# A change to a kernel

A Trainium2 kernel in Tile for eight cores. Each change is traced through the code before it is run; then its result is given, and at the end why.

## The inputs

From the reference program:

~~~python
kernel_name = 'mk_xattn_ffn_d1_seqx_r4_23e59d'
~~~

The reference program's inputs, by name, type and shape, before any split over the cores:

~~~text
x: bfloat16 [8, 256, 256]
ctx_768: bfloat16 [8, 256, 192]
L0_xattn_Wq: bfloat16 [256, 256]
L0_xattn_Wk: bfloat16 [256, 192]
L0_xattn_Wv: bfloat16 [256, 192]
L0_xattn_Wo: bfloat16 [256, 256]
L0_xattn_bo: bfloat16 [256]
L0_ffn_gw: bfloat16 [256, 32]
L0_ffn_gb: bfloat16 [32]
L0_ffn_w1: bfloat16 [32, 256, 128]
L0_ffn_b1: bfloat16 [32, 128]
L0_ffn_w3: bfloat16 [32, 256, 128]
L0_ffn_b3: bfloat16 [32, 128]
L0_ffn_w2: bfloat16 [32, 128, 256]
L0_ffn_b2: bfloat16 [32, 256]
L0_ffn_sw1: bfloat16 [256, 256]
L0_ffn_sb1: bfloat16 [256]
L0_ffn_sw3: bfloat16 [256, 256]
L0_ffn_sb3: bfloat16 [256]
L0_ffn_sw2: bfloat16 [256, 256]
L0_ffn_sb2: bfloat16 [256]
~~~

## The kernel

This version passes the check below.

~~~python
from contextlib import ExitStack
import concourse.bass as bass
from concourse import mybir
from concourse.libnrt import PhysicalAddress
from concourse.masks import make_identity
from concourse.replica_groups import get_dma_mask_from_physical, logical_to_physical_core_id
F32 = mybir.dt.float32
BF = mybir.dt.bfloat16
ALU = mybir.AluOpType
ACT = mybir.ActivationFunctionType
AX = mybir.AxisListType
MEM = bass.MemoryType
ET = mybir.EngineType
def input_shard_spec():
    ax = ("core_a", "core_b", "hbm")
    return {"x": (ax, None, None), "ctx_768": (ax, None, None)}
def kernel(tc, ins, outs):
    nc = tc.nc
    out = outs[0]
    E, NH, T, D, C, I = 32, 4, 2, 256, 192, 128
    LAG = 16
    WARM0 = 12
    with ExitStack() as es:
        cp = es.enter_context(tc.tile_pool(name="const", bufs=1))
        wk = es.enter_context(tc.tile_pool(name="work", bufs=2))
        sp_ = es.enter_context(tc.tile_pool(name="sp", bufs=6))
        gp = es.enter_context(tc.tile_pool(name="gp", bufs=LAG + 4))
        dram = es.enter_context(tc.tile_pool(name="dram", bufs=1, space=MEM.DRAM))
        ps = es.enter_context(tc.tile_pool(name="ps", bufs=7, space=MEM.PSUM))
        yp = es.enter_context(tc.tile_pool(name="yp", bufs=1, space=MEM.PSUM))
        x_sb = cp.tile([128, T, D], BF, name="x_sb")
        ctx_sb = cp.tile([128, T, C], BF, name="ctx_sb")
        wq_sb = cp.tile([128, 2, D], BF, name="wq_sb")
        wk_sb = cp.tile([128, 2, C], BF, name="wk_sb")
        wv_sb = cp.tile([128, 2, C], BF, name="wv_sb")
        wo_sb = cp.tile([128, 2, D], BF, name="wo_sb")
        bo_sb = cp.tile([128, D], BF, name="bo_sb")
        gb_sb = cp.tile([128, E], BF, name="gb_sb")
        gw_sb = cp.tile([128, 2, E], BF, name="gw_sb")
        bstack = cp.tile([128, I], BF, name="bstack")
        b2_sb = cp.tile([128, D], BF, name="b2_sb")
        sw1_sb = cp.tile([128, 2, D], BF, name="sw1_sb")
        sw3_sb = cp.tile([128, 2, D], BF, name="sw3_sb")
        sw2_sb = cp.tile([128, 2, D], BF, name="sw2_sb")
        w1_sb = cp.tile([128, E, 2, I], BF, name="w1_sb")
        w3_sb = cp.tile([128, E, 2, I], BF, name="w3_sb")
        w2_sb = cp.tile([128, E, D], BF, name="w2_sb")
        ident = cp.tile([128, 128], BF, name="ident")
        warm = cp.tile([128, 512], BF, name="warm")
        every = [cp.tile([128, 8, D], BF, name=f"every{t}") for t in range(T)]
        mine = [cp.tile([128, D], BF, name=f"mine{t}") for t in range(T)]
        nc.sync.dma_start(out=x_sb[:], in_=ins["x"].rearrange("b (t p) d -> p (b t) d", p=128))
        nc.scalar.dma_start(out=ctx_sb[:], in_=ins["ctx_768"].rearrange("b (t p) d -> p (b t) d", p=128))
        nc.sync.dma_start(out=wq_sb[:], in_=ins["L0_xattn_Wq"].rearrange("(t p) d -> p t d", p=128))
        nc.scalar.dma_start(out=wk_sb[:], in_=ins["L0_xattn_Wk"].rearrange("(t p) d -> p t d", p=128))
        nc.sync.dma_start(out=wv_sb[:], in_=ins["L0_xattn_Wv"].rearrange("(t p) d -> p t d", p=128))
        nc.sync.dma_start(out=wo_sb[:], in_=ins["L0_xattn_Wo"].rearrange("(t p) d -> p t d", p=128))
        nc.vector.memset(warm[:], 0.0)
        make_identity(nc, ident[:])
        mpad = cp.tile([128, T, 128], BF, name="mpad")
        nc.vector.memset(mpad[:], 0.0)
        epst = cp.tile([128, 1], F32, name="epst")
        nc.vector.memset(epst[:], 1e-5)
        qpad = cp.tile([128, NH, D], BF, name="qpad")
        nc.vector.memset(qpad[:], 0.0)
        ones64 = cp.tile([128, 64], BF, name="ones64")
        nc.vector.memset(ones64[:], 1.0)
        negsel = cp.tile([128, NH, 128], BF, name="negsel")
        nc.gpsimd.memset(negsel[:], 0.0)
        nc.gpsimd.affine_select(out=negsel[:], in_=negsel[:], compare_op=ALU.not_equal, fill=-1.0,
                                base=0, pattern=[[-1, NH], [0, 128]], channel_multiplier=1)
        nc.gpsimd.memset(bstack[:], 0.0)
        nc.gpsimd.memset(b2_sb[:], 0.0)
        nc.gpsimd.dma_start(out=bo_sb[:], in_=ins["L0_xattn_bo"][None, :].to_broadcast([128, D]))
        nc.gpsimd.dma_start(out=gw_sb[:], in_=ins["L0_ffn_gw"].rearrange("(p k) e -> p k e", k=2))
        nc.gpsimd.dma_start(out=gb_sb[:], in_=ins["L0_ffn_gb"][None, :].to_broadcast([128, E]))
        nc.gpsimd.dma_start(out=bstack[0:32, :], in_=ins["L0_ffn_b1"][:, :])
        nc.gpsimd.dma_start(out=bstack[32:64, :], in_=ins["L0_ffn_b3"][:, :])
        nc.gpsimd.dma_start(out=bstack[64:66, :], in_=ins["L0_ffn_sb1"].rearrange("(a i) -> a i", a=2))
        nc.gpsimd.dma_start(out=bstack[66:68, :], in_=ins["L0_ffn_sb3"].rearrange("(a i) -> a i", a=2))
        cwpad = cp.tile([128, T, 128], BF, name="cwpad")
        nc.gpsimd.memset(cwpad[:], 0.0)
        nc.gpsimd.memset(cwpad[:, :, 32:33], 1.0)
        nc.gpsimd.dma_start(out=b2_sb[0:32, :], in_=ins["L0_ffn_b2"][:, :])
        nc.gpsimd.dma_start(out=b2_sb[32:33, :], in_=ins["L0_ffn_sb2"][None, :])
        for t in range(T):
            nc.gpsimd.memset(every[t][:], 0.0)
        nc.sync.dma_start(out=sw1_sb[:], in_=ins["L0_ffn_sw1"].rearrange("(p k) f -> p k f", k=2))
        nc.sync.dma_start(out=sw3_sb[:], in_=ins["L0_ffn_sw3"].rearrange("(p k) f -> p k f", k=2))
        CH = 4
        for e0 in range(0, E, CH):
            sl = slice(e0, e0 + CH)
            nc.sync.dma_start(out=w1_sb[:, sl], in_=ins["L0_ffn_w1"][sl].rearrange("e (p k) i -> p e k i", k=2))
            nc.sync.dma_start(out=w3_sb[:, sl], in_=ins["L0_ffn_w3"][sl].rearrange("e (p k) i -> p e k i", k=2))
        nc.sync.dma_start(out=sw2_sb[:], in_=ins["L0_ffn_sw2"].rearrange("(j p) f -> p j f", p=128))
        for e0 in range(0, E, CH):
            sl = slice(e0, e0 + CH)
            nc.sync.dma_start(out=w2_sb[:, sl], in_=ins["L0_ffn_w2"][sl].rearrange("e i d -> i e d"))
        cc = es.enter_context(tc.collective(replica_groups=[list(range(8))],
                                            shared_outs=[e[:] for e in every], sems=2))
        es.enter_context(tc.manual_schedule(engines={ET.PE, ET.Activation, ET.DVE}))
        nc.scalar.preload_act_table_set("natural_log_exp_and_others")
        def bank(shape, dt=F32):
            return ps.tile(shape, dt, name="bank", tag="bank")
        y = yp.tile([128, T, D], F32, name="y")
        def warmup(n, cols=512):
            for _ in range(n):
                nc.tensor.matmul(y[:].rearrange("p t d -> p (t d)")[:, 0:cols], lhsT=warm[:, 0:128], rhs=warm[:, 0:cols],
                                 start=True, stop=True)
        def copy(eng, dst, src):
            if eng == "act":
                nc.scalar.copy(dst, src)
            else:
                nc.vector.tensor_copy(dst, src)
        def tr(srcs):
            n = srcs[0].shape[-1]
            b = bank([128, len(srcs), 128], BF)
            for i, s in enumerate(srcs):
                nc.tensor.transpose(b[0:n, i, :], s, ident[:])
            return b[0:n]
        def mm(o, l, r, start=True, stop=True, skip=False):
            nc.tensor.matmul(o, lhsT=l, rhs=r, start=start, stop=stop, skip_group_check=skip)
        f2 = lambda ap: ap.rearrange("p t q -> p (t q)")
        warmup(WARM0)
        xn = cp.tile([128, T, D], BF, name="xn")
        st = cp.tile([128, T, 6], F32, name="st")
        mv = cp.tile([128, T, 2], F32, name="mv")
        lg1 = cp.tile([128, T], F32, name="lg1")
        rs1 = cp.tile([128, T], F32, name="rs1")
        for t in range(T):
            nc.vector.bn_stats(out=st[:, t], in_=x_sb[:, t])
        for t in range(T):
            nc.vector.bn_aggr(out=mv[:, t], in_=st[:, t])
        nc.scalar.activation(lg1[:], mv[:, :, 1], ACT.Ln, bias=epst[:, 0:1], scale=1.0)
        nc.scalar.activation(rs1[:], lg1[:], ACT.Exp, scale=-0.5)
        ctxT = cp.tile([96, 2, T, 128], BF, name="ctxT")
        wqT = cp.tile([128, 2, 2, 128], BF, name="wqT")
        wkT = cp.tile([96, 2, 2, 128], BF, name="wkT")
        wvT = cp.tile([96, 2, 2, 128], BF, name="wvT")
        woT = cp.tile([128, 2, 2, 128], BF, name="woT")
        xnT = cp.tile([128, 2, T, 128], BF, name="xnT")
        fl = lambda tl: tl[:].rearrange("p c t q -> p (c t) q")
        b = tr([ctx_sb[:, t, c * 96:(c + 1) * 96] for c in range(2) for t in range(T)])
        copy("dve", fl(ctxT), b)
        b = tr([wq_sb[:, o, d * 128:(d + 1) * 128] for d in range(2) for o in range(2)])
        copy("act", fl(wqT), b)
        b = tr([wk_sb[:, o, c * 96:(c + 1) * 96] for c in range(2) for o in range(2)])
        copy("act", fl(wkT), b)
        for t in range(T):
            nc.vector.tensor_scalar(out=xn[:, t], in0=x_sb[:, t], scalar1=mv[:, t, 0:1], scalar2=rs1[:, t:t + 1],
                                    op0=ALU.subtract, op1=ALU.mult)
        kT = cp.tile([128, 2, 256], BF, name="kT")
        b = tr([xn[:, t, d * 128:(d + 1) * 128] for d in range(2) for t in range(T)])
        copy("dve", fl(xnT), b)
        bk = bank([128, 2, 256])
        for o in range(2):
            for c in range(2):
                mm(bk[:, o], wkT[:, c, o], f2(ctxT[:, c]), c == 0, c == 1)
        copy("act", kT[:], bk[:])
        for o in range(2):
            b = bank([128, 256])
            for c in range(2):
                mm(b[:], wqT[:, c, o], f2(xnT[:, c]), c == 0, c == 1)
            copy("dve", qpad[0:64, 2 * o], b[0:64])
            copy("act", qpad[64:128, 2 * o + 1], b[64:128])
        mT = cp.tile([128, T, 128], BF, name="mT")
        sb_ = {}
        for t in range(T):
            for pr in range(2):
                b = bank([128, 2, 256])
                for hh in range(2):
                    mm(b[:, hh], qpad[:, 2 * pr + hh, t * 128:(t + 1) * 128], kT[:, pr])
                sb_[t, pr] = b
        b = tr([wv_sb[:, o, c * 96:(c + 1) * 96] for c in range(2) for o in range(2)])
        copy("act", fl(wvT), b)
        for pr in range(2):
            nc.vector.tensor_reduce(out=mpad[:, 0, 2 * pr:2 * pr + 2], in_=sb_[0, pr][:], axis=AX.X, op=ALU.max)
        v_sb = cp.tile([128, T, D], BF, name="v_sb")
        bv = bank([128, 2, 256])
        for t in range(T):
            for c in range(2):
                mm(bv[:, t], ctxT[:, c, t], f2(wvT[:, c]), c == 0, c == 1)
        copy("act", v_sb[:], bv[:])
        P_sb = cp.tile([128, T, T, NH, 128], BF, name="P_sb")
        def st_scores(t, kt):
            b = bank([128, NH, 128])
            for h in range(NH):
                mm(b[:, h], kT[:, h // 2, kt * 128:(kt + 1) * 128], qpad[:, h, t * 128:(t + 1) * 128],
                   h == 0, False, True)
            return b
        def st_shift(b, t):
            for h in range(NH):
                mm(b[:, h], negsel[:, h], mT[:, t], False, h == NH - 1, True)
        def exp_(b, t, kt):
            nc.scalar.activation(P_sb[:, t, kt], b[:], ACT.Exp, scale=0.125)
        stb = {}
        for kt in range(2):
            stb[0, kt] = st_scores(0, kt)
        b = tr([mpad[:, 0]])
        copy("act", mT[:, 0:1], b)
        for kt in range(2):
            st_shift(stb[0, kt], 0)
            exp_(stb[0, kt], 0, kt)
        for pr in range(2):
            nc.vector.tensor_reduce(out=mpad[:, 1, 2 * pr:2 * pr + 2], in_=sb_[1, pr][:], axis=AX.X, op=ALU.max)
        for kt in range(2):
            stb[1, kt] = st_scores(1, kt)
        b = tr([mpad[:, 1]])
        copy("act", mT[:, 1:2], b)
        for kt in range(2):
            st_shift(stb[1, kt], 1)
        xb = cp.tile([128, T, D], F32, name="xb")
        for t in range(T):
            nc.gpsimd.tensor_tensor(out=xb[:, t], in0=x_sb[:, t], in1=bo_sb[:], op=ALU.add)
        oT = cp.tile([128, 2, T, 128], BF, name="oT")
        x1 = cp.tile([128, T, D], F32, name="x1")
        xn2 = cp.tile([128, T, D], BF, name="xn2")
        xn2T = cp.tile([128, 2, T, 128], BF, name="xn2T")
        lgs = cp.tile([128, T, E], F32, name="lgs")
        biasT = cp.tile([128, 68], F32, name="biasT")
        st2 = cp.tile([128, T, 6], F32, name="st2")
        mv2 = cp.tile([128, T, 2], F32, name="mv2")
        lg2 = cp.tile([128, T], F32, name="lg2")
        rs2 = cp.tile([128, T], F32, name="rs2")
        lden = [cp.tile([128, 2, 128], F32, name=f"lden{t}") for t in range(T)]
        rden = [cp.tile([128, 2, 128], F32, name=f"rden{t}") for t in range(T)]
        bo_, bd_, bp_ = {}, {}, {}
        def den_av(t):
            bd_[t] = bank([128, 2, 128])
            bo_[t] = bank([128, 2, 128])
            for which in range(2):
                for pr in range(2):
                    for kt in range(2):
                        for hh in range(2):
                            h = 2 * pr + hh
                            hs = slice(hh * 64, hh * 64 + 64)
                            dst = (bd_ if which == 0 else bo_)[t]
                            w = ones64[:] if which == 0 else v_sb[:, kt, h * 64:(h + 1) * 64]
                            mm(dst[hs, pr], w, P_sb[:, t, kt, h], kt == 0, kt == 1)
        def recip(t):
            nc.scalar.activation(lden[t][:], bd_[t][:], ACT.Ln)
            nc.scalar.activation(rden[t][:], lden[t][:], ACT.Exp, scale=-1.0)
        def norm_o(t):
            nc.vector.tensor_tensor(out=oT[:, :, t], in0=bo_[t][:], in1=rden[t][:], op=ALU.mult)
        def proj(t):
            bp_[t] = bank([128, D])
            for c in range(2):
                mm(bp_[t][:], oT[:, c, t], f2(woT[:, c]), c == 0, c == 1)
        def resid_stats(t):
            nc.vector.tensor_tensor(out=x1[:, t], in0=bp_[t][:], in1=xb[:, t], op=ALU.add)
            nc.vector.bn_stats(out=st2[:, t], in_=x1[:, t])
            nc.vector.bn_aggr(out=mv2[:, t], in_=st2[:, t])
        def rstd(t):
            nc.scalar.activation(lg2[:, t:t + 1], mv2[:, t, 1:2], ACT.Ln, bias=epst[:, 0:1], scale=1.0)
            nc.scalar.activation(rs2[:, t:t + 1], lg2[:, t:t + 1], ACT.Exp, scale=-0.5)
        def norm2(t):
            nc.vector.tensor_scalar(out=xn2[:, t], in0=x1[:, t], scalar1=mv2[:, t, 0:1], scalar2=rs2[:, t:t + 1],
                                    op0=ALU.subtract, op1=ALU.mult)
        def tr2(t, eng):
            b = tr([xn2[:, t].rearrange("p (d k) -> p k d", k=2)[:, k] for k in range(2)])
            copy(eng, xn2T[:, :, t], b)
        def gate_mm(t):
            b = bank([128, E])
            for k in range(2):
                mm(b[:], xn2T[:, k, t], gw_sb[:, k], k == 0, k == 1)
            return b
        def gate_add(t, b):
            nc.vector.tensor_tensor(out=lgs[:, t], in0=b[:], in1=gb_sb[:], op=ALU.add)
        den_av(0)
        for kt in range(2):
            exp_(stb[1, kt], 1, kt)
        recip(0)
        norm_o(0)
        b = tr([wo_sb[:, o, d * 128:(d + 1) * 128] for d in range(2) for o in range(2)])
        copy("dve", fl(woT), b)
        b = tr([bstack[:]])
        copy("dve", biasT[:, None, :], b[:, :, 0:68])
        den_av(1)
        proj(0)
        recip(1)
        resid_stats(0)
        rstd(0)
        norm_o(1)
        proj(1)
        norm2(0)
        tr2(0, "act")
        resid_stats(1)
        rstd(1)
        g0 = gate_mm(0)
        norm2(1)
        gate_add(0, g0)
        tr2(1, "act")
        g1 = gate_mm(1)
        gate_add(1, g1)
        xr = [f2(xn2T[:, k]) for k in range(2)]
        n = E + 2
        gt = {}
        hb = {}
        def stage1_mm(i):
            if i < 2:
                w1 = [sw1_sb[:, k, i * 128:(i + 1) * 128] for k in range(2)]
                w3 = [sw3_sb[:, k, i * 128:(i + 1) * 128] for k in range(2)]
            else:
                w1 = [w1_sb[:, i - 2, k] for k in range(2)]
                w3 = [w3_sb[:, i - 2, k] for k in range(2)]
            h1 = bank([128, 256])
            h3 = bank([128, 256])
            for k in range(2):
                mm(h1[:], w1[k], xr[k], k == 0, k == 1)
            for k in range(2):
                mm(h3[:], w3[k], xr[k], k == 0, k == 1)
            hb[i] = (h1, h3)
        def stage1_el(i):
            bc1, bc3 = (64 + i, 66 + i) if i < 2 else (i - 2, 30 + i)
            h1, h3 = hb.pop(i)
            s = sp_.tile([128, 256], BF, name="s")
            nc.scalar.activation(s[:], h1[:], ACT.Silu, bias=biasT[:, bc1:bc1 + 1])
            g = gp.tile([128, 256], BF, name="g")
            nc.vector.scalar_tensor_tensor(out=g[:], in0=h3[:], scalar=biasT[:, bc3:bc3 + 1], in1=s[:],
                                           op0=ALU.add, op1=ALU.mult)
            gt[i] = g
        g2s = {}
        def gated(i):
            g = gt.pop(i)
            if i >= 2:
                g2 = g2p.tile([128, 256], BF, name=f"g2_{i}")
                nc.vector.tensor_tensor(out=g2[:], in0=g[:], in1=cwb[(i - 2) // 8][:, (i - 2) % 8], op=ALU.mult)
                g = g2
            g2s[i] = g
        def stage2(i, t, last):
            w2 = sw2_sb[:, i] if i < 2 else w2_sb[:, i - 2]
            mm(y[:, t], g2s[i][:, t * 128:(t + 1) * 128], w2, False, last, True)
        g2p = es.enter_context(tc.tile_pool(name="g2p", bufs=1))
        cwT = cp.tile([128, T, 128], BF, name="cwT")
        cwb = [cp.tile([128, 8, T * 128], BF, name=f"cwb{i}") for i in range(4)]
        mx = wk.tile([128, T], F32, name="mx")
        nc.vector.tensor_reduce(out=mx[:], in_=lgs[:], axis=AX.X, op=ALU.max)
        ls = wk.tile([128, T, E], F32, name="ls")
        nc.vector.tensor_tensor(out=ls[:], in0=lgs[:], in1=mx[:, :, None].to_broadcast([128, T, E]), op=ALU.subtract)
        pe_ = wk.tile([128, T, E], F32, name="pe_")
        nc.scalar.activation(pe_[:], ls[:], ACT.Exp)
        nc.scalar.preload_act_table_set("silu_and_others")
        for i in range(3):
            stage1_mm(i)
        sm = wk.tile([128, T], F32, name="sm")
        rsm = wk.tile([128, T], F32, name="rsm")
        sc = wk.tile([128, T, E], F32, name="sc")
        G = T * 8
        s4 = sc[:].rearrange("p t (g j two) -> p (t g) j two", j=2, two=2)
        pmx = wk.tile([128, G, 2], F32, name="pmx")
        pmn = wk.tile([128, G, 2], F32, name="pmn")
        prs = wk.tile([128, G, 3], F32, name="prs")
        gs = wk.tile([128, T, 8], F32, name="gs")
        g8 = wk.tile([128, T, 8], F32, name="g8")
        keep = wk.tile([128, T, 8], F32, name="keep")
        msk = wk.tile([128, T, E], F32, name="msk")
        e8 = wk.tile([128, T, 8], F32, name="e8")
        sel = wk.tile([128, T, E], F32, name="sel")
        V = nc.vector
        V.tensor_reduce(out=sm[:], in_=pe_[:], axis=AX.X, op=ALU.add)
        V.reciprocal(rsm[:], sm[:])
        V.tensor_tensor(out=sc[:], in0=pe_[:], in1=rsm[:, :, None].to_broadcast([128, T, E]), op=ALU.mult)
        V.tensor_tensor(out=pmx[:], in0=s4[:, :, :, 0], in1=s4[:, :, :, 1], op=ALU.max)
        V.tensor_tensor(out=pmn[:], in0=s4[:, :, :, 0], in1=s4[:, :, :, 1], op=ALU.min)
        V.tensor_tensor(out=prs[:, :, 2], in0=pmx[:, :, 0], in1=pmx[:, :, 1], op=ALU.add)
        V.tensor_tensor(out=prs[:, :, 0:2], in0=pmx[:], in1=pmn[:], op=ALU.add)
        V.tensor_reduce(out=gs[:].rearrange("p t g -> p (t g)"), in_=prs[:], axis=AX.X, op=ALU.max)
        for t in range(T):
            V.max(out=g8[:, t], in_=gs[:, t])
        V.tensor_tensor(out=keep[:], in0=gs[:], in1=g8[:, :, 3:4].to_broadcast([128, T, 8]), op=ALU.is_ge)
        V.tensor_tensor(out=msk[:].rearrange("p t (g j) -> p (t g) j", j=4),
                        in0=sc[:].rearrange("p t (g j) -> p (t g) j", j=4),
                        in1=keep[:].rearrange("p t g -> p (t g)")[:, :, None].to_broadcast([128, G, 4]), op=ALU.mult)
        for t in range(T):
            V.max(out=e8[:, t], in_=msk[:, t])
        V.tensor_tensor(out=sel[:], in0=msk[:], in1=e8[:, :, 3:4].to_broadcast([128, T, E]), op=ALU.is_ge)
        V.tensor_tensor(out=cwpad[:, :, 0:E], in0=msk[:], in1=sel[:], op=ALU.mult)
        for i in range(3):
            stage1_el(i)
        for i in range(3, 5):
            stage1_mm(i)
            stage1_el(i)
        b = tr([cwpad[:, t] for t in range(T)])
        copy("dve", cwT[:], b)
        cw_d = dram.tile([E, T * 128], BF, name="cw_d")
        nc.gpsimd.dma_start(out=cw_d[:], in_=cwT[0:E].rearrange("p t q -> p (t q)"))
        for i in range(4):
            nc.gpsimd.dma_start(out=cwb[i][:].rearrange("p e q -> p (e q)"),
                                in_=cw_d[8 * i:8 * i + 8, :].rearrange("e q -> (e q)")[None, :].to_broadcast([128, 8 * 256]))
        for t in range(T):
            mm(y[:, t], cwT[:, t], b2_sb[:], t == 0, False, True)
        for i in range(5, n):
            stage1_mm(i)
            stage1_el(i)
            j = i - LAG
            if j >= 0:
                gated(j)
                stage2(j, 0, False)
        y1 = 0
        for j in range(n - LAG, n):
            gated(j)
            stage2(j, 0, j == n - 1)
            stage2(y1, 1, False)
            y1 += 1
        while y1 < n:
            stage2(y1, 1, y1 == n - 1)
            y1 += 1
        def finish(t):
            nc.vector.tensor_tensor(out=mine[t][:], in0=y[:, t], in1=x1[:, t], op=ALU.add)
            recv = cc.sems[t]
            for arm in tc.SwitchCoreId([ET.Pool], n=128):
                me = arm.logical % 8
                base = arm.logical - me
                root = logical_to_physical_core_id(base, arm.node_id_4)
                if me:
                    pa = PhysicalAddress.from_phys(root, node_id=arm.node_id_4)
                    cc.remote_dma(every[t][:, me], mine[t][:], remote_sem=recv, pid=pa.pnc, routing_id=pa.rid,
                                  dma_engine_mask=get_dma_mask_from_physical(arm.pa.phys, root))
                else:
                    tot = 0
                    for r in range(1, 8):
                        ph = logical_to_physical_core_id(base + r, arm.node_id_4)
                        tot += bin(get_dma_mask_from_physical(ph, root)).count("1")
                    cc.wait_entry_barrier(synchronizes=[every[t][:]])
                    cc.wait_inc(recv, tot, acquire=[every[t][:]])
            o = out.rearrange("r (t p) d -> t p r d", p=128)[t]
            nc.sync.dma_start(out=o[:, 0], in_=mine[t][:])
            nc.sync.dma_start(out=o[:, 1:8], in_=every[t][:, 1:8])
        for t in range(T):
            finish(t)
~~~

## The check

Each version is built for the chip and then run in the instruction-level simulator with its race detector on. The run must end, and the outputs must be finite and agree with the reference within bounds. A version can fail by a data race, a semaphore race, a deadlock, NaN or inf, wrong values, a read of memory that it has not written, or a refusal by the build. The simulator fills memory that was never written with NaN and refuses most reads of bytes that still belong to an earlier tile. Tile gives a tile its slot at its first write; tiles of one tag take their slots in the order in which the code first writes them, while other ready work may be reordered; a deadlock over slots is found when the kernel is built.

## Change 1, to the kernel above

~~~diff
--- before.py
+++ after.py
@@ -18,15 +18,15 @@
     nc = tc.nc
     out = outs[0]
     E, NH, T, D, C, I = 32, 4, 2, 256, 192, 128
-    LAG = 16
-    WARM0 = 12
+    LAG = 20
+    EARLY = 4
     with ExitStack() as es:
         cp = es.enter_context(tc.tile_pool(name="const", bufs=1))
         wk = es.enter_context(tc.tile_pool(name="work", bufs=2))
         sp_ = es.enter_context(tc.tile_pool(name="sp", bufs=6))
         gp = es.enter_context(tc.tile_pool(name="gp", bufs=LAG + 4))
         dram = es.enter_context(tc.tile_pool(name="dram", bufs=1, space=MEM.DRAM))
-        ps = es.enter_context(tc.tile_pool(name="ps", bufs=7, space=MEM.PSUM))
+        ps = es.enter_context(tc.tile_pool(name="ps", bufs=6, space=MEM.PSUM))
         yp = es.enter_context(tc.tile_pool(name="yp", bufs=1, space=MEM.PSUM))
         x_sb = cp.tile([128, T, D], BF, name="x_sb")
         ctx_sb = cp.tile([128, T, C], BF, name="ctx_sb")
@@ -34,7 +34,7 @@
         wk_sb = cp.tile([128, 2, C], BF, name="wk_sb")
         wv_sb = cp.tile([128, 2, C], BF, name="wv_sb")
         wo_sb = cp.tile([128, 2, D], BF, name="wo_sb")
-        bo_sb = cp.tile([128, D], BF, name="bo_sb")
+        bo_sb = cp.tile([1, D], BF, name="bo_sb")
         gb_sb = cp.tile([128, E], BF, name="gb_sb")
         gw_sb = cp.tile([128, 2, E], BF, name="gw_sb")
         bstack = cp.tile([128, I], BF, name="bstack")
@@ -50,41 +50,54 @@
         every = [cp.tile([128, 8, D], BF, name=f"every{t}") for t in range(T)]
         mine = [cp.tile([128, D], BF, name=f"mine{t}") for t in range(T)]
         nc.sync.dma_start(out=x_sb[:], in_=ins["x"].rearrange("b (t p) d -> p (b t) d", p=128))
-        nc.scalar.dma_start(out=ctx_sb[:], in_=ins["ctx_768"].rearrange("b (t p) d -> p (b t) d", p=128))
-        nc.sync.dma_start(out=wq_sb[:], in_=ins["L0_xattn_Wq"].rearrange("(t p) d -> p t d", p=128))
-        nc.scalar.dma_start(out=wk_sb[:], in_=ins["L0_xattn_Wk"].rearrange("(t p) d -> p t d", p=128))
-        nc.sync.dma_start(out=wv_sb[:], in_=ins["L0_xattn_Wv"].rearrange("(t p) d -> p t d", p=128))
+        nc.scalar.dma_start(out=ctx_sb[:], in_=ins["ctx_768"].rearrange("b (p t) d -> p (b t) d", p=128))
+        nc.sync.dma_start(out=wk_sb[:], in_=ins["L0_xattn_Wk"].rearrange("(p t) d -> p t d", p=128))
+        nc.scalar.dma_start(out=wq_sb[:], in_=ins["L0_xattn_Wq"].rearrange("(t p) d -> p t d", p=128))
+        nc.sync.dma_start(out=wv_sb[:], in_=ins["L0_xattn_Wv"].rearrange("(p t) d -> p t d", p=128))
         nc.sync.dma_start(out=wo_sb[:], in_=ins["L0_xattn_Wo"].rearrange("(t p) d -> p t d", p=128))
         nc.vector.memset(warm[:], 0.0)
         make_identity(nc, ident[:])
+        expo = cp.tile([128, 1], F32, name="expo")
+        nc.vector.memset(expo[:], -0.5)
         mpad = cp.tile([128, T, 128], BF, name="mpad")
         nc.vector.memset(mpad[:], 0.0)
-        epst = cp.tile([128, 1], F32, name="epst")
-        nc.vector.memset(epst[:], 1e-5)
         qpad = cp.tile([128, NH, D], BF, name="qpad")
         nc.vector.memset(qpad[:], 0.0)
-        ones64 = cp.tile([128, 64], BF, name="ones64")
-        nc.vector.memset(ones64[:], 1.0)
+        v_sb = cp.tile([128, T, NH, 65], BF, name="v_sb")
+        nc.vector.memset(v_sb[:, :, :, 64:65], 1.0)
+        ones1 = cp.tile([1, 128], BF, name="ones1")
+        nc.vector.memset(ones1[:], 1.0)
         negsel = cp.tile([128, NH, 128], BF, name="negsel")
         nc.gpsimd.memset(negsel[:], 0.0)
         nc.gpsimd.affine_select(out=negsel[:], in_=negsel[:], compare_op=ALU.not_equal, fill=-1.0,
                                 base=0, pattern=[[-1, NH], [0, 128]], channel_multiplier=1)
         nc.gpsimd.memset(bstack[:], 0.0)
         nc.gpsimd.memset(b2_sb[:], 0.0)
-        nc.gpsimd.dma_start(out=bo_sb[:], in_=ins["L0_xattn_bo"][None, :].to_broadcast([128, D]))
+        xn = cp.tile([128, T, D], BF, name="xn")
+        st = cp.tile([128, T, 6], F32, name="st")
+        mv = cp.tile([128, T, 2], F32, name="mv")
+        ve1 = cp.tile([128, T], F32, name="ve1")
+        rs1 = cp.tile([128, T], F32, name="rs1")
+        es.enter_context(tc.manual_schedule(engines={ET.PE, ET.Activation, ET.DVE, ET.Pool}))
+        nc.scalar.preload_act_table_set("exp_and_others")
+        for t in range(T):
+            nc.vector.bn_stats(out=st[:, t], in_=x_sb[:, t])
+        for t in range(T):
+            nc.vector.bn_aggr(out=mv[:, t], in_=st[:, t])
+        nc.gpsimd.tensor_scalar(out=ve1[:], in0=mv[:, :, 1], scalar1=1e-5, scalar2=None, op0=ALU.add)
+        nc.gpsimd.tensor_tensor(out=rs1[:], in0=ve1[:], in1=expo[:].to_broadcast([128, T]), op=ALU.pow)
+        cwpad = cp.tile([128, T, 128], BF, name="cwpad")
+        nc.gpsimd.dma_start(out=bo_sb[:], in_=ins["L0_xattn_bo"][None, :])
         nc.gpsimd.dma_start(out=gw_sb[:], in_=ins["L0_ffn_gw"].rearrange("(p k) e -> p k e", k=2))
         nc.gpsimd.dma_start(out=gb_sb[:], in_=ins["L0_ffn_gb"][None, :].to_broadcast([128, E]))
         nc.gpsimd.dma_start(out=bstack[0:32, :], in_=ins["L0_ffn_b1"][:, :])
         nc.gpsimd.dma_start(out=bstack[32:64, :], in_=ins["L0_ffn_b3"][:, :])
         nc.gpsimd.dma_start(out=bstack[64:66, :], in_=ins["L0_ffn_sb1"].rearrange("(a i) -> a i", a=2))
         nc.gpsimd.dma_start(out=bstack[66:68, :], in_=ins["L0_ffn_sb3"].rearrange("(a i) -> a i", a=2))
-        cwpad = cp.tile([128, T, 128], BF, name="cwpad")
         nc.gpsimd.memset(cwpad[:], 0.0)
         nc.gpsimd.memset(cwpad[:, :, 32:33], 1.0)
         nc.gpsimd.dma_start(out=b2_sb[0:32, :], in_=ins["L0_ffn_b2"][:, :])
         nc.gpsimd.dma_start(out=b2_sb[32:33, :], in_=ins["L0_ffn_sb2"][None, :])
-        for t in range(T):
-            nc.gpsimd.memset(every[t][:], 0.0)
         nc.sync.dma_start(out=sw1_sb[:], in_=ins["L0_ffn_sw1"].rearrange("(p k) f -> p k f", k=2))
         nc.sync.dma_start(out=sw3_sb[:], in_=ins["L0_ffn_sw3"].rearrange("(p k) f -> p k f", k=2))
         CH = 4
@@ -96,17 +109,12 @@
         for e0 in range(0, E, CH):
             sl = slice(e0, e0 + CH)
             nc.sync.dma_start(out=w2_sb[:, sl], in_=ins["L0_ffn_w2"][sl].rearrange("e i d -> i e d"))
-        cc = es.enter_context(tc.collective(replica_groups=[list(range(8))],
-                                            shared_outs=[e[:] for e in every], sems=2))
-        es.enter_context(tc.manual_schedule(engines={ET.PE, ET.Activation, ET.DVE}))
-        nc.scalar.preload_act_table_set("natural_log_exp_and_others")
         def bank(shape, dt=F32):
             return ps.tile(shape, dt, name="bank", tag="bank")
-        y = yp.tile([128, T, D], F32, name="y")
-        def warmup(n, cols=512):
+        y = [yp.tile([128, 512], F32, name=f"y{t}") for t in range(T)]
+        def fill(n, cols=256):
             for _ in range(n):
-                nc.tensor.matmul(y[:].rearrange("p t d -> p (t d)")[:, 0:cols], lhsT=warm[:, 0:128], rhs=warm[:, 0:cols],
-                                 start=True, stop=True)
+                nc.tensor.matmul(y[0][:, 0:cols], lhsT=warm[:, 0:128], rhs=warm[:, 0:cols], start=True, stop=True)
         def copy(eng, dst, src):
             if eng == "act":
                 nc.scalar.copy(dst, src)
@@ -121,67 +129,54 @@
         def mm(o, l, r, start=True, stop=True, skip=False):
             nc.tensor.matmul(o, lhsT=l, rhs=r, start=start, stop=stop, skip_group_check=skip)
         f2 = lambda ap: ap.rearrange("p t q -> p (t q)")
-        warmup(WARM0)
-        xn = cp.tile([128, T, D], BF, name="xn")
-        st = cp.tile([128, T, 6], F32, name="st")
-        mv = cp.tile([128, T, 2], F32, name="mv")
-        lg1 = cp.tile([128, T], F32, name="lg1")
-        rs1 = cp.tile([128, T], F32, name="rs1")
-        for t in range(T):
-            nc.vector.bn_stats(out=st[:, t], in_=x_sb[:, t])
-        for t in range(T):
-            nc.vector.bn_aggr(out=mv[:, t], in_=st[:, t])
-        nc.scalar.activation(lg1[:], mv[:, :, 1], ACT.Ln, bias=epst[:, 0:1], scale=1.0)
-        nc.scalar.activation(rs1[:], lg1[:], ACT.Exp, scale=-0.5)
         ctxT = cp.tile([96, 2, T, 128], BF, name="ctxT")
         wqT = cp.tile([128, 2, 2, 128], BF, name="wqT")
-        wkT = cp.tile([96, 2, 2, 128], BF, name="wkT")
-        wvT = cp.tile([96, 2, 2, 128], BF, name="wvT")
+        wkT = cp.tile([96, 2, 256], BF, name="wkT")
+        wvT = cp.tile([96, 2, 256], BF, name="wvT")
         woT = cp.tile([128, 2, 2, 128], BF, name="woT")
         xnT = cp.tile([128, 2, T, 128], BF, name="xnT")
+        kT = cp.tile([128, 2, 256], BF, name="kT")
+        biasT = cp.tile([128, 68], F32, name="biasT")
         fl = lambda tl: tl[:].rearrange("p c t q -> p (c t) q")
+        inter = lambda tl: tl[:].rearrange("q c (p t) -> q c t p", t=2)
+        quad = lambda b: b.rearrange("q (c t) p -> q c t p", t=2)
+        fill(12)
         b = tr([ctx_sb[:, t, c * 96:(c + 1) * 96] for c in range(2) for t in range(T)])
         copy("dve", fl(ctxT), b)
+        b = tr([wk_sb[:, o, c * 96:(c + 1) * 96] for c in range(2) for o in range(2)])
+        copy("act", inter(wkT), quad(b))
         b = tr([wq_sb[:, o, d * 128:(d + 1) * 128] for d in range(2) for o in range(2)])
         copy("act", fl(wqT), b)
-        b = tr([wk_sb[:, o, c * 96:(c + 1) * 96] for c in range(2) for o in range(2)])
-        copy("act", fl(wkT), b)
         for t in range(T):
             nc.vector.tensor_scalar(out=xn[:, t], in0=x_sb[:, t], scalar1=mv[:, t, 0:1], scalar2=rs1[:, t:t + 1],
                                     op0=ALU.subtract, op1=ALU.mult)
-        kT = cp.tile([128, 2, 256], BF, name="kT")
         b = tr([xn[:, t, d * 128:(d + 1) * 128] for d in range(2) for t in range(T)])
         copy("dve", fl(xnT), b)
         bk = bank([128, 2, 256])
         for o in range(2):
             for c in range(2):
-                mm(bk[:, o], wkT[:, c, o], f2(ctxT[:, c]), c == 0, c == 1)
+                mm(bk[:, o], wkT[:, c, o * 128:(o + 1) * 128], f2(ctxT[:, c]), c == 0, c == 1)
         copy("act", kT[:], bk[:])
+        bwv = tr([wv_sb[:, o, c * 96:(c + 1) * 96] for c in range(2) for o in range(2)])
         for o in range(2):
             b = bank([128, 256])
             for c in range(2):
                 mm(b[:], wqT[:, c, o], f2(xnT[:, c]), c == 0, c == 1)
             copy("dve", qpad[0:64, 2 * o], b[0:64])
             copy("act", qpad[64:128, 2 * o + 1], b[64:128])
+        copy("act", inter(wvT), quad(bwv))
         mT = cp.tile([128, T, 128], BF, name="mT")
+        P_sb = cp.tile([128, T, T, NH, 128], BF, name="P_sb")
         sb_ = {}
-        for t in range(T):
+        def scores(t):
             for pr in range(2):
                 b = bank([128, 2, 256])
                 for hh in range(2):
                     mm(b[:, hh], qpad[:, 2 * pr + hh, t * 128:(t + 1) * 128], kT[:, pr])
                 sb_[t, pr] = b
-        b = tr([wv_sb[:, o, c * 96:(c + 1) * 96] for c in range(2) for o in range(2)])
-        copy("act", fl(wvT), b)
-        for pr in range(2):
-            nc.vector.tensor_reduce(out=mpad[:, 0, 2 * pr:2 * pr + 2], in_=sb_[0, pr][:], axis=AX.X, op=ALU.max)
-        v_sb = cp.tile([128, T, D], BF, name="v_sb")
-        bv = bank([128, 2, 256])
-        for t in range(T):
-            for c in range(2):
-                mm(bv[:, t], ctxT[:, c, t], f2(wvT[:, c]), c == 0, c == 1)
-        copy("act", v_sb[:], bv[:])
-        P_sb = cp.tile([128, T, T, NH, 128], BF, name="P_sb")
+        def rowmax(t):
+            for pr in range(2):
+                nc.vector.tensor_reduce(out=mpad[:, t, 2 * pr:2 * pr + 2], in_=sb_[t, pr][:], axis=AX.X, op=ALU.max)
         def st_scores(t, kt):
             b = bank([128, NH, 128])
             for h in range(NH):
@@ -193,7 +188,18 @@
                 mm(b[:, h], negsel[:, h], mT[:, t], False, h == NH - 1, True)
         def exp_(b, t, kt):
             nc.scalar.activation(P_sb[:, t, kt], b[:], ACT.Exp, scale=0.125)
+        scores(0)
+        rowmax(0)
+        bv = bank([128, 2, 256])
+        for t in range(T):
+            for c in range(2):
+                mm(bv[:, t], ctxT[:, c, t], wvT[:, c], c == 0, c == 1)
+        copy("act", v_sb[:, :, :, 0:64], bv[:].rearrange("p t (h w) -> p t h w", h=NH))
+        scores(1)
+        rowmax(1)
         stb = {}
+        b = tr([wo_sb[:, o, d * 128:(d + 1) * 128] for d in range(2) for o in range(2)])
+        copy("act", fl(woT), b)
         for kt in range(2):
             stb[0, kt] = st_scores(0, kt)
         b = tr([mpad[:, 0]])
@@ -201,60 +207,53 @@
         for kt in range(2):
             st_shift(stb[0, kt], 0)
             exp_(stb[0, kt], 0, kt)
-        for pr in range(2):
-            nc.vector.tensor_reduce(out=mpad[:, 1, 2 * pr:2 * pr + 2], in_=sb_[1, pr][:], axis=AX.X, op=ALU.max)
         for kt in range(2):
             stb[1, kt] = st_scores(1, kt)
         b = tr([mpad[:, 1]])
-        copy("act", mT[:, 1:2], b)
+        copy("dve", mT[:, 1:2], b)
         for kt in range(2):
             st_shift(stb[1, kt], 1)
-        xb = cp.tile([128, T, D], F32, name="xb")
-        for t in range(T):
-            nc.gpsimd.tensor_tensor(out=xb[:, t], in0=x_sb[:, t], in1=bo_sb[:], op=ALU.add)
+            exp_(stb[1, kt], 1, kt)
+        b = tr([bstack[:]])
+        copy("dve", biasT[:, None, :], b[:, :, 0:68])
+        o_sb = cp.tile([128, T, D], BF, name="o_sb")
         oT = cp.tile([128, 2, T, 128], BF, name="oT")
         x1 = cp.tile([128, T, D], F32, name="x1")
         xn2 = cp.tile([128, T, D], BF, name="xn2")
         xn2T = cp.tile([128, 2, T, 128], BF, name="xn2T")
         lgs = cp.tile([128, T, E], F32, name="lgs")
-        biasT = cp.tile([128, 68], F32, name="biasT")
         st2 = cp.tile([128, T, 6], F32, name="st2")
         mv2 = cp.tile([128, T, 2], F32, name="mv2")
-        lg2 = cp.tile([128, T], F32, name="lg2")
+        ve2 = cp.tile([128, T], F32, name="ve2")
         rs2 = cp.tile([128, T], F32, name="rs2")
-        lden = [cp.tile([128, 2, 128], F32, name=f"lden{t}") for t in range(T)]
-        rden = [cp.tile([128, 2, 128], F32, name=f"rden{t}") for t in range(T)]
-        bo_, bd_, bp_ = {}, {}, {}
-        def den_av(t):
-            bd_[t] = bank([128, 2, 128])
-            bo_[t] = bank([128, 2, 128])
-            for which in range(2):
-                for pr in range(2):
-                    for kt in range(2):
-                        for hh in range(2):
-                            h = 2 * pr + hh
-                            hs = slice(hh * 64, hh * 64 + 64)
-                            dst = (bd_ if which == 0 else bo_)[t]
-                            w = ones64[:] if which == 0 else v_sb[:, kt, h * 64:(h + 1) * 64]
-                            mm(dst[hs, pr], w, P_sb[:, t, kt, h], kt == 0, kt == 1)
-        def recip(t):
-            nc.scalar.activation(lden[t][:], bd_[t][:], ACT.Ln)
-            nc.scalar.activation(rden[t][:], lden[t][:], ACT.Exp, scale=-1.0)
+        rden = cp.tile([128, T, NH], F32, name="rden")
+        av_, bp_ = {}, {}
+        def av(t, kt):
+            if kt == 0:
+                av_[t] = bank([128, NH, 65])
+            for h in range(NH):
+                mm(av_[t][:, h], P_sb[:, t, kt, h], v_sb[:, kt, h], kt == 0 and h == 0, kt == 1 and h == NH - 1, True)
         def norm_o(t):
-            nc.vector.tensor_tensor(out=oT[:, :, t], in0=bo_[t][:], in1=rden[t][:], op=ALU.mult)
+            nc.vector.reciprocal(rden[:, t], av_[t][:, :, 64])
+            nc.vector.tensor_tensor(out=o_sb[:, t].rearrange("p (h w) -> p h w", h=NH), in0=av_[t][:, :, 0:64],
+                                    in1=rden[:, t, :, None].to_broadcast([128, NH, 64]), op=ALU.mult)
+        def tr_o(t, eng):
+            b = tr([o_sb[:, t, c * 128:(c + 1) * 128] for c in range(2)])
+            copy(eng, oT[:, :, t], b)
+        def resid(t):
+            bp_[t] = bank([128, D])
+            mm(bp_[t][:], ident[:], x_sb[:, t], True, False)
+            mm(bp_[t][:], ones1[:], bo_sb[:], False, False)
         def proj(t):
-            bp_[t] = bank([128, D])
             for c in range(2):
-                mm(bp_[t][:], oT[:, c, t], f2(woT[:, c]), c == 0, c == 1)
-        def resid_stats(t):
-            nc.vector.tensor_tensor(out=x1[:, t], in0=bp_[t][:], in1=xb[:, t], op=ALU.add)
-            nc.vector.bn_stats(out=st2[:, t], in_=x1[:, t])
+                mm(bp_[t][:], oT[:, c, t], f2(woT[:, c]), False, c == 1)
+        def stats(t):
+            nc.vector.bn_stats(out=st2[:, t], in_=bp_[t][:])
             nc.vector.bn_aggr(out=mv2[:, t], in_=st2[:, t])
-        def rstd(t):
-            nc.scalar.activation(lg2[:, t:t + 1], mv2[:, t, 1:2], ACT.Ln, bias=epst[:, 0:1], scale=1.0)
-            nc.scalar.activation(rs2[:, t:t + 1], lg2[:, t:t + 1], ACT.Exp, scale=-0.5)
+            nc.gpsimd.tensor_scalar(out=ve2[:, t:t + 1], in0=mv2[:, t, 1:2], scalar1=1e-5, scalar2=None, op0=ALU.add)
+            nc.gpsimd.tensor_tensor(out=rs2[:, t:t + 1], in0=ve2[:, t:t + 1], in1=expo[:], op=ALU.pow)
         def norm2(t):
-            nc.vector.tensor_scalar(out=xn2[:, t], in0=x1[:, t], scalar1=mv2[:, t, 0:1], scalar2=rs2[:, t:t + 1],
+            nc.vector.tensor_scalar(out=xn2[:, t], in0=bp_[t][:], scalar1=mv2[:, t, 0:1], scalar2=rs2[:, t:t + 1],
                                     op0=ALU.subtract, op1=ALU.mult)
         def tr2(t, eng):
             b = tr([xn2[:, t].rearrange("p (d k) -> p k d", k=2)[:, k] for k in range(2)])
@@ -263,63 +262,34 @@
             b = bank([128, E])
             for k in range(2):
                 mm(b[:], xn2T[:, k, t], gw_sb[:, k], k == 0, k == 1)
-            return b
-        def gate_add(t, b):
             nc.vector.tensor_tensor(out=lgs[:, t], in0=b[:], in1=gb_sb[:], op=ALU.add)
-        den_av(0)
-        for kt in range(2):
-            exp_(stb[1, kt], 1, kt)
-        recip(0)
-        norm_o(0)
-        b = tr([wo_sb[:, o, d * 128:(d + 1) * 128] for d in range(2) for o in range(2)])
-        copy("dve", fl(woT), b)
-        b = tr([bstack[:]])
-        copy("dve", biasT[:, None, :], b[:, :, 0:68])
-        den_av(1)
-        proj(0)
-        recip(1)
-        resid_stats(0)
-        rstd(0)
-        norm_o(1)
-        proj(1)
-        norm2(0)
-        tr2(0, "act")
-        resid_stats(1)
-        rstd(1)
-        g0 = gate_mm(0)
-        norm2(1)
-        gate_add(0, g0)
-        tr2(1, "act")
-        g1 = gate_mm(1)
-        gate_add(1, g1)
         xr = [f2(xn2T[:, k]) for k in range(2)]
         n = E + 2
-        gt = {}
-        hb = {}
-        def stage1_mm(i):
+        gt, hb, g2s = {}, {}, {}
+        def weights(i):
             if i < 2:
-                w1 = [sw1_sb[:, k, i * 128:(i + 1) * 128] for k in range(2)]
-                w3 = [sw3_sb[:, k, i * 128:(i + 1) * 128] for k in range(2)]
-            else:
-                w1 = [w1_sb[:, i - 2, k] for k in range(2)]
-                w3 = [w3_sb[:, i - 2, k] for k in range(2)]
-            h1 = bank([128, 256])
-            h3 = bank([128, 256])
-            for k in range(2):
-                mm(h1[:], w1[k], xr[k], k == 0, k == 1)
-            for k in range(2):
-                mm(h3[:], w3[k], xr[k], k == 0, k == 1)
-            hb[i] = (h1, h3)
+                return ([sw1_sb[:, k, i * 128:(i + 1) * 128] for k in range(2)],
+                        [sw3_sb[:, k, i * 128:(i + 1) * 128] for k in range(2)])
+            return [w1_sb[:, i - 2, k] for k in range(2)], [w3_sb[:, i - 2, k] for k in range(2)]
+        def stage1_mm(i, t=None):
+            if i not in hb:
+                hb[i] = bank([128, 2, 256])
+            cs = slice(0, 256) if t is None else slice(t * 128, (t + 1) * 128)
+            for j, w in enumerate(weights(i)):
+                for k in range(2):
+                    mm(hb[i][:, j, cs], w[k], xr[k][:, cs], k == 0, k == 1)
         def stage1_el(i):
             bc1, bc3 = (64 + i, 66 + i) if i < 2 else (i - 2, 30 + i)
-            h1, h3 = hb.pop(i)
+            h = hb.pop(i)
             s = sp_.tile([128, 256], BF, name="s")
-            nc.scalar.activation(s[:], h1[:], ACT.Silu, bias=biasT[:, bc1:bc1 + 1])
+            nc.scalar.activation(s[:], h[:, 0], ACT.Silu, bias=biasT[:, bc1:bc1 + 1])
             g = gp.tile([128, 256], BF, name="g")
-            nc.vector.scalar_tensor_tensor(out=g[:], in0=h3[:], scalar=biasT[:, bc3:bc3 + 1], in1=s[:],
+            nc.vector.scalar_tensor_tensor(out=g[:], in0=h[:, 1], scalar=biasT[:, bc3:bc3 + 1], in1=s[:],
                                            op0=ALU.add, op1=ALU.mult)
             gt[i] = g
-        g2s = {}
+        g2p = es.enter_context(tc.tile_pool(name="g2p", bufs=1))
+        cwT = cp.tile([128, T, 128], BF, name="cwT")
+        cwb = [cp.tile([128, 8, T * 128], BF, name=f"cwb{i}") for i in range(4)]
         def gated(i):
             g = gt.pop(i)
             if i >= 2:
@@ -329,19 +299,41 @@
             g2s[i] = g
         def stage2(i, t, last):
             w2 = sw2_sb[:, i] if i < 2 else w2_sb[:, i - 2]
-            mm(y[:, t], g2s[i][:, t * 128:(t + 1) * 128], w2, False, last, True)
-        g2p = es.enter_context(tc.tile_pool(name="g2p", bufs=1))
-        cwT = cp.tile([128, T, 128], BF, name="cwT")
-        cwb = [cp.tile([128, 8, T * 128], BF, name=f"cwb{i}") for i in range(4)]
+            mm(y[t][:, 0:256], g2s[i][:, t * 128:(t + 1) * 128], w2, False, last, True)
+        av(0, 0)
+        av(0, 1)
+        resid(0)
+        norm_o(0)
+        av(1, 0)
+        tr_o(0, "act")
+        av(1, 1)
+        norm_o(1)
+        proj(0)
+        stats(0)
+        resid(1)
+        tr_o(1, "act")
+        proj(1)
+        norm2(0)
+        stats(1)
+        tr2(0, "act")
+        norm2(1)
+        stage1_mm(0, 0)
+        gate_mm(0)
+        stage1_mm(1, 0)
+        nc.scalar.copy(x1[:, 0], bp_[0][:])
+        tr2(1, "act")
+        stage1_mm(2, 0)
+        gate_mm(1)
+        nc.scalar.copy(x1[:, 1], bp_[1][:])
+        for i in range(3):
+            stage1_mm(i, 1)
         mx = wk.tile([128, T], F32, name="mx")
+        ls = wk.tile([128, T, E], F32, name="ls")
+        pe_ = wk.tile([128, T, E], F32, name="pe_")
         nc.vector.tensor_reduce(out=mx[:], in_=lgs[:], axis=AX.X, op=ALU.max)
-        ls = wk.tile([128, T, E], F32, name="ls")
         nc.vector.tensor_tensor(out=ls[:], in0=lgs[:], in1=mx[:, :, None].to_broadcast([128, T, E]), op=ALU.subtract)
-        pe_ = wk.tile([128, T, E], F32, name="pe_")
         nc.scalar.activation(pe_[:], ls[:], ACT.Exp)
         nc.scalar.preload_act_table_set("silu_and_others")
-        for i in range(3):
-            stage1_mm(i)
         sm = wk.tile([128, T], F32, name="sm")
         rsm = wk.tile([128, T], F32, name="rsm")
         sc = wk.tile([128, T, E], F32, name="sc")
@@ -357,56 +349,80 @@
         e8 = wk.tile([128, T, 8], F32, name="e8")
         sel = wk.tile([128, T, E], F32, name="sel")
         V = nc.vector
-        V.tensor_reduce(out=sm[:], in_=pe_[:], axis=AX.X, op=ALU.add)
-        V.reciprocal(rsm[:], sm[:])
-        V.tensor_tensor(out=sc[:], in0=pe_[:], in1=rsm[:, :, None].to_broadcast([128, T, E]), op=ALU.mult)
-        V.tensor_tensor(out=pmx[:], in0=s4[:, :, :, 0], in1=s4[:, :, :, 1], op=ALU.max)
-        V.tensor_tensor(out=pmn[:], in0=s4[:, :, :, 0], in1=s4[:, :, :, 1], op=ALU.min)
-        V.tensor_tensor(out=prs[:, :, 2], in0=pmx[:, :, 0], in1=pmx[:, :, 1], op=ALU.add)
-        V.tensor_tensor(out=prs[:, :, 0:2], in0=pmx[:], in1=pmn[:], op=ALU.add)
-        V.tensor_reduce(out=gs[:].rearrange("p t g -> p (t g)"), in_=prs[:], axis=AX.X, op=ALU.max)
-        for t in range(T):
-            V.max(out=g8[:, t], in_=gs[:, t])
-        V.tensor_tensor(out=keep[:], in0=gs[:], in1=g8[:, :, 3:4].to_broadcast([128, T, 8]), op=ALU.is_ge)
-        V.tensor_tensor(out=msk[:].rearrange("p t (g j) -> p (t g) j", j=4),
-                        in0=sc[:].rearrange("p t (g j) -> p (t g) j", j=4),
-                        in1=keep[:].rearrange("p t g -> p (t g)")[:, :, None].to_broadcast([128, G, 4]), op=ALU.mult)
-        for t in range(T):
-            V.max(out=e8[:, t], in_=msk[:, t])
-        V.tensor_tensor(out=sel[:], in0=msk[:], in1=e8[:, :, 3:4].to_broadcast([128, T, E]), op=ALU.is_ge)
-        V.tensor_tensor(out=cwpad[:, :, 0:E], in0=msk[:], in1=sel[:], op=ALU.mult)
-        for i in range(3):
+        def gate_ops():
+            V.tensor_reduce(out=sm[:], in_=pe_[:], axis=AX.X, op=ALU.add)
+            V.reciprocal(rsm[:], sm[:])
+            yield
+            V.tensor_tensor(out=sc[:], in0=pe_[:], in1=rsm[:, :, None].to_broadcast([128, T, E]), op=ALU.mult)
+            V.tensor_tensor(out=pmx[:], in0=s4[:, :, :, 0], in1=s4[:, :, :, 1], op=ALU.max)
+            V.tensor_tensor(out=pmn[:], in0=s4[:, :, :, 0], in1=s4[:, :, :, 1], op=ALU.min)
+            yield
+            V.tensor_tensor(out=prs[:, :, 2], in0=pmx[:, :, 0], in1=pmx[:, :, 1], op=ALU.add)
+            V.tensor_tensor(out=prs[:, :, 0:2], in0=pmx[:], in1=pmn[:], op=ALU.add)
+            yield
+            V.tensor_reduce(out=gs[:].rearrange("p t g -> p (t g)"), in_=prs[:], axis=AX.X, op=ALU.max)
+            yield
+            for t in range(T):
+                V.max(out=g8[:, t], in_=gs[:, t])
+            V.tensor_tensor(out=keep[:], in0=gs[:], in1=g8[:, :, 3:4].to_broadcast([128, T, 8]), op=ALU.is_ge)
+            yield
+            V.tensor_tensor(out=msk[:].rearrange("p t (g j) -> p (t g) j", j=4),
+                            in0=sc[:].rearrange("p t (g j) -> p (t g) j", j=4),
+                            in1=keep[:].rearrange("p t g -> p (t g)")[:, :, None].to_broadcast([128, G, 4]),
+                            op=ALU.mult)
+            yield
+            for t in range(T):
+                V.max(out=e8[:, t], in_=msk[:, t])
+            yield
+            V.tensor_tensor(out=sel[:], in0=msk[:], in1=e8[:, :, 3:4].to_broadcast([128, T, E]), op=ALU.is_ge)
+            yield
+            V.tensor_tensor(out=cwpad[:, :, 0:E], in0=msk[:], in1=sel[:], op=ALU.mult)
+        go = gate_ops()
+        next(go)
+        for i in range(3, EARLY):
+            stage1_mm(i)
+        ne = EARLY
+        i = 0
+        while True:
+            if next(go, "end") == "end":
+                break
+            if next(go, "end") == "end":
+                break
             stage1_el(i)
-        for i in range(3, 5):
-            stage1_mm(i)
-            stage1_el(i)
+            stage1_mm(ne)
+            i += 1
+            ne += 1
+        cw_d = dram.tile([E, T * 128], BF, name="cw_d")
         b = tr([cwpad[:, t] for t in range(T)])
-        copy("dve", cwT[:], b)
-        cw_d = dram.tile([E, T * 128], BF, name="cw_d")
+        copy("act", cwT[:], b)
         nc.gpsimd.dma_start(out=cw_d[:], in_=cwT[0:E].rearrange("p t q -> p (t q)"))
-        for i in range(4):
-            nc.gpsimd.dma_start(out=cwb[i][:].rearrange("p e q -> p (e q)"),
-                                in_=cw_d[8 * i:8 * i + 8, :].rearrange("e q -> (e q)")[None, :].to_broadcast([128, 8 * 256]))
-        for t in range(T):
-            mm(y[:, t], cwT[:, t], b2_sb[:], t == 0, False, True)
-        for i in range(5, n):
-            stage1_mm(i)
-            stage1_el(i)
-            j = i - LAG
+        for q in range(4):
+            nc.gpsimd.dma_start(out=cwb[q][:].rearrange("p e q -> p (e q)"),
+                                in_=cw_d[8 * q:8 * q + 8, :].rearrange("e q -> (e q)")[None, :].to_broadcast([128, 8 * 256]))
+        for t in range(T):
+            mm(y[t][:, 0:256], cwT[:, t], b2_sb[:], True, False, True)
+        for e in range(i, n):
+            if ne < n:
+                stage1_mm(ne)
+                ne += 1
+            j = e - LAG
             if j >= 0:
                 gated(j)
-                stage2(j, 0, False)
-        y1 = 0
+            stage1_el(e)
+            if j - 1 >= 0:
+                stage2(j - 1, 0, False)
         for j in range(n - LAG, n):
             gated(j)
+        for j in range(n - LAG - 1, n):
             stage2(j, 0, j == n - 1)
-            stage2(y1, 1, False)
-            y1 += 1
-        while y1 < n:
-            stage2(y1, 1, y1 == n - 1)
-            y1 += 1
-        def finish(t):
-            nc.vector.tensor_tensor(out=mine[t][:], in0=y[:, t], in1=x1[:, t], op=ALU.add)
+        for j in range(n):
+            stage2(j, 1, j == n - 1)
+        cc = es.enter_context(tc.collective(replica_groups=[list(range(8))],
+                                            shared_outs=[e[:] for e in every], sems=2))
+        outv = out.rearrange("r (t p) d -> t p r d", p=128)
+        for t in range(T):
+            nc.vector.tensor_tensor(out=mine[t][:], in0=y[t][:, 0:256], in1=x1[:, t], op=ALU.add)
+            nc.scalar.dma_start(out=outv[t][:, 0], in_=mine[t][:])
             recv = cc.sems[t]
             for arm in tc.SwitchCoreId([ET.Pool], n=128):
                 me = arm.logical % 8
@@ -423,8 +439,4 @@
                         tot += bin(get_dma_mask_from_physical(ph, root)).count("1")
                     cc.wait_entry_barrier(synchronizes=[every[t][:]])
                     cc.wait_inc(recv, tot, acquire=[every[t][:]])
-            o = out.rearrange("r (t p) d -> t p r d", p=128)[t]
-            nc.sync.dma_start(out=o[:, 0], in_=mine[t][:])
-            nc.sync.dma_start(out=o[:, 1:8], in_=every[t][:, 1:8])
-        for t in range(T):
-            finish(t)
+            nc.sync.dma_start(out=outv[t][:, 1:8], in_=every[t][:, 1:8])
~~~

### Trace

1. Hunks in order.
   - LAG becomes 20 and EARLY 4; gp has 24 slots and ps six banks.
   - bo_sb shrinks to one partition.
   - ctx, Wk and Wv load as "(p t)".
   - expo, ones1 and a 65-wide v_sb are new; epst and ones64 go.
   - The LayerNorm statistics move up, with `pow` on Pool. Manual schedule now includes Pool.
   - Both `nc.gpsimd.memset(every[t][:], 0.0)` calls go.
   - y becomes two tiles. wkT and wvT are interleaved.
   - scores/rowmax are reordered. av replaces den_av. The residual goes through the PE, and x1 is copied from PSUM by ACT.
   - stage1 shares one bank for h1 and h3 and is partly split by t.
   - The gate becomes a generator, and the stage-2 loops are rewritten.
   - The collective is entered at the end; row 0 leaves on the ACT queue.

2. PSUM space. `y = [yp.tile([128, 512], F32, ...)]` gives two banks of 2 KiB, and ps has six, so eight in all. hb is 2·256·4 = 2048 bytes, exactly one bank. av_ is 4·65·4 = 1040 bytes. All fit.

3. Do the "(p t)" loads permute anything wrongly? wk_sb[p, o] is row 2p+o. The transpose puts it at b[:, (c,o), p], and `inter(wkT)` stores it at column 2p+o, so `wkT[:, c, o*128:...]` is in natural order; wvT likewise. The context keys are permuted, but kT and v_sb both come from the same ctxT[:, c, t], so the softmax sum pairs each key with its own value. Values hold.

4. Is av's accumulation legal? In `mm(av_[t][:, h], ..., kt == 0 and h == 0, ...)` only the first matmul starts. The Trainium skill's PSUM page says start clears the bits of the whole bank in the written quadrants. Heads 1 to 3 then overwrite at kt=0 on disjoint columns and add at kt=1. Column 64 of v_sb is memset to 1.0, and the ACT copy fills 0:64 with shape [128,2,4,64]. The denominator is av_[:, :, 64], and norm_o has one PSUM input per instruction. Sound.

5. resid and proj: ident times x_sb starts, ones1 [1,128] times bo_sb [1,256] adds, and two proj matmuls add, the last with stop. They form one group in one bank, and other groups in between use other banks. bn_stats reads 256 columns from PSUM on DVE. Complete.

6. Do ACT and DVE meet in bp's bank? norm2(0) reads bp_[0] on DVE. xn2 then feeds tr2(0) on PE, whose ACT copy precedes `nc.scalar.copy(x1[:, 0], bp_[0][:])` on in-order ACT. The chain orders them. For t=1, norm2(1), tr2(1) and the x1[:,1] copy form the same chain. In stage1_el the DVE op reads s, so it follows the Silu on the same bank.

7. Split stage1: hb[0][:, j, 0:128] for j=0 and 1 completes, then the second halves start. Each start clears bits, not finished data, and each group is closed before the next starts. Nothing is lost.

8. Bank deadlock? Count live tiles. At tr2(1): bp1, hb0, hb1 and the new tile, with bp0 going at an ACT copy that stands earlier. That is at most five, counting bp0. At hb2 and gate_mm(1): bp1, hb0, hb1, hb2 and the gate tile, five. Would strict rotation bind? Numbering the bank tiles from the ctx transpose, tr2(1) is the 32nd and would wait on the 26th (bp1), whose last reader follows tr2(1)'s copy on ACT: a cycle. The Tile scheduler allocates from a free pool, so another slot already released, such as tr2(0)'s, serves instead. No cycle under that rule.

9. Generator by hand. The first `next(go)` runs to rsm; there are eight yields. Trip 1: sc to pmn, then prs; el(0), mm(4). Trip 2: gs, keep; el(1), mm(5). Trip 3: msk, e8; el(2), mm(6). Trip 4: sel, then the cwpad write returns "end" and breaks. So i=3 and ne=7. hb3 to hb6 plus the cwpad transpose is five, and mm(7) makes six at most.

10. Final loops, n=34. At e=3, mm(7) and el(3). At e=20, gated(0). At e=21, gated(1) and stage2(0,0). At e=33, gated(13) and stage2(12,0). Then gated(14..33), stage2(13..33, 0) and all 34 for t=1. Nothing is skipped or doubled. Live g tiles: g0 and g1 held to the end plus at most 20, which is 22 of 24.

11. y: fill closes groups in y[0]; each y[t] then restarts with `True` at the b2 matmul, and stage2 adds. Separate banks keep the two starts apart.

12. Pool operands: ve1 and ve2 read SBUF, and rs uses `expo[:]` holding -0.5, memset earlier on DVE. None is in PSUM. The Trainium skill does not say whether GPSIMD takes `pow`; that line remains open. Its two instructions work on the same partitions, so each Q7 core reads its own results.

13. ACT sets: exp_and_others serves Exp and copy up to pe_; silu is loaded after that Exp. No Ln remains. epst, ones64, xb and lden have no surviving reader.

14. every: who writes it now? With the memsets gone, the writers are `cc.remote_dma(every[t][:, me], mine[t][:], ...)`, which lands in the root's SBUF, and the root acquires that with `wait_inc`. On a core with me=3, nothing arrives: every sender takes `root` as its target. Yet `nc.sync.dma_start(out=outv[t][:, 1:8], in_=every[t][:, 1:8])` stands outside the arms and runs on all eight cores.

15. Does any line close that? On the root, columns 1 to 7 are all received and ordered by the acquire. On the seven others, 7·256 bf16 values per partition are read with no local write, so the fill of NaN goes to those cores' `out`. In the old code the memset made them zeros. Those zeros could not match a full reference, so non-root output is evidently not compared in those rows; a lenient treatment of the copy is therefore possible. No printed line guards the read, though.

16. Entering the collective late: Pool reaches it after the cw_d transfers, and senders wait for nothing from the root's later work. The tiles named in shared_outs have no earlier write; how the builder places them is not shown.

17. Weighing. Arithmetic, banks and slots come out clean. The certain event is the non-root read of every[t][:, 1:8], never written on those cores, on every schedule. The GPSIMD `pow` is only possible trouble. The forecast is a failure on the unwritten read, with real doubt because only the root's rows carry the result.

Verdict before the run: it reads memory that it has not written, or goes out of bounds (chance of passing: 42 in 100).

### Result

The version read memory that it had not written, or went out of bounds.

~~~text
concourse.bass_interp.WorkerFailure: Worker process crashed during simulation: 2 (exit code 1), 7 (exit code 1), 8 (exit code 1)
Worker 2 raised RuntimeError: Attempt to read data for sbuf tensor every0_133 (id: 25) accessed memory that's uninitialized
(The other workers' errors are in this exception's `raised`, and on stderr.)
~~~

## Trying a fix

Steps 14 and 15 found this fault. The message's `every0_133` is `every[0]`, read by the `every[t][:, 1:8]` store; workers 2, 7 and 8 are likely non-root. `every[1]` has the same slip. Restoring both memsets before the collective gives each core a local write.

~~~diff
--- before.py
+++ after.py
@@ -99,4 +99,6 @@
         nc.gpsimd.dma_start(out=b2_sb[0:32, :], in_=ins["L0_ffn_b2"][:, :])
         nc.gpsimd.dma_start(out=b2_sb[32:33, :], in_=ins["L0_ffn_sb2"][None, :])
+        for t in range(T):
+            nc.gpsimd.memset(every[t][:], 0.0)
         nc.sync.dma_start(out=sw1_sb[:], in_=ins["L0_ffn_sw1"].rearrange("(p k) f -> p k f", k=2))
         nc.sync.dma_start(out=sw3_sb[:], in_=ins["L0_ffn_sw3"].rearrange("(p k) f -> p k f", k=2))
~~~

Both tiles are written on all eight cores before the final stores, and the passing kernel produced the same zeros. The memsets precede the collective and the root's entry barrier, so remote writes should follow them. No space is added. The remaining risk is a race through the later collective entry, or wrong values that the crash hid; both look unlikely. Chance of passing: 85 in 100.

The patched version passed the check.

The pass confirms the unwritten read as the fault and shows no second one behind it; the patched version was not run on a chip. The patch cures that read and gives up only the removal of the two Pool memsets. The code reads just columns 1:8 of each tile, so a memset of those alone, at the same place, would likely do; no run tested it.

## Why change 1 failed

The deciding rule comes from the message: bytes in a core's SBUF must have been written there before a DMA on that core reads them. Before the change the two memsets of `every` protected the final store on the seven senders. They give defined zeros, not gathered rows.

On a chip the senders would likely copy leftover SBUF bytes into their own rows 1 to 7, while the root's received rows stay sound. The patched version leaves zeros there and is accepted, so likely only the checker objects; not run.

The trace in hindsight. Steps 14 and 15 decided it, with the true cause.

Step 8 is false in "at most five, counting bp0": `gate_mm(0)`'s tile can also still be held, so bp0, bp1, hb0, the gate tile, hb1 and the new tile make six. Six still fit the six banks. Its "five" for hb2 and `gate_mm(1)` is short in the same way: at hb2, bp0, bp1, hb0, the first gate tile, hb1 and tr2(1)'s tile can all still be held, so hb2 would be a seventh and waits for a slot. The pending ACT copies and the DVE add that free those slots do not need hb2, so no cycle follows.

Step 15 is false in "the fill of NaN goes to those cores' `out`": the read itself is refused.

Step 15's "evidently not compared" was inferred from an unprinted check; the patched version, zeros included, agrees with it. That version also settles for the build and simulator the `pow` left open in step 12, the slot question of step 8 and the late collective of step 16.

To carry over. When a change removes the initial memset of a buffer that remote cores fill, check which cores receive the remote writes and whether, on every core that reads the buffer, including those outside the receiving arm, the bytes it reads are written first, by a local write or by a remote write that the read waits for.
